# ALiBi attention, quantized GLU, selective-scan mixer and 2-of-4 sparse GLU

A Trainium2 kernel in Tile, and a series of changes to it. Each change is traced through the code, then its result is given.

The kernel keeps the residual `x` in SBUF for the whole run and adds four blocks to it: causal attention over 16 heads, a GLU with ternary-quantized weights, a selective scan over 512-token units, and a GLU that keeps two of every four hidden values. `layernorm_T` normalizes rows on VectorE and ScalarE and transposes them through TensorE into `xT`. Matmul results go through three PSUM tags, `big`, `mm` and `acc`, which occupy all eight banks, and VectorE, ScalarE and GpSimd do the elementwise work. Each block opens its own SBUF pools and closes them at its end, while `const`, `ln` and later `wp` stay open to the end and `qw` is open from the quantization to `qctx.close()`. Semaphores derived from the accesses to each tile order the engines, and a slot passes to the next tile of its tag only after every access to the earlier tile.

## The inputs

The reference program's inputs, by name, type and shape:

~~~text
L0_attn_resid_pre: float32 [2, 1024, 256]
L0_attn_Wq: float32 [2048, 256]
L0_attn_Wk: float32 [2048, 256]
L0_attn_Wv: float32 [2048, 256]
L0_attn_Wo: float32 [256, 2048]
L0_ffn_w_gate_up: float32 [2048, 256]
L0_ffn_w_proj: float32 [256, 1024]
L1_attn_in_proj_weight: float32 [1024, 256]
L1_attn_conv1d_weight: float32 [512, 4]
L1_attn_x_proj_weight: float32 [160, 512]
L1_attn_dt_proj_weight: float32 [512, 128]
L1_attn_dt_proj_bias: float32 [512]
L1_attn_A_log: float32 [512, 16]
L1_attn_D: float32 [512]
L1_attn_out_proj_weight: float32 [256, 512]
L1_ffn_w_gate: float32 [256, 1024]
L1_ffn_w_up: float32 [256, 1024]
L1_ffn_w_down: float32 [1024, 256]
~~~

## The kernel

This version passes the check below.

~~~python
import math
from contextlib import ExitStack
import concourse.bass as bass
import concourse.tile as tile
from concourse import mybir
from concourse._compat import with_exitstack
from concourse.masks import make_identity
F32 = mybir.dt.float32
BF16 = mybir.dt.bfloat16
AF = mybir.ActivationFunctionType
ALU = mybir.AluOpType
AX = mybir.AxisListType
PSUM = bass.MemoryType.PSUM
P = 128
B, S, D = 2, 1024, 256
H, DH = 16, 128
KC = D // P
NT = S // P
HG = 2
NHG = H // HG
LAG = 2
FF = 1024
NFC = FF // P
GRP = 64
DI, DN, DR, DC = 512, 16, 128, 4
NDC = DI // P
NX = DR + 2 * DN
U = 512
UT = U // P
NU = S // U
LN_EPS = 1e-5
RMS_EPS = 2.0 ** -23
CLIP = 1024.0
MASKED = -1.0e30
BF16_1E_8 = 172.0 * 2.0 ** -34
SLOPES = [2.0 ** (-0.5 * (i + 1)) for i in range(H)]
@with_exitstack
def kernel_body(
    ctx: ExitStack,
    tc: tile.TileContext,
    x_in: bass.AP,
    wqT: bass.AP,
    wkT: bass.AP,
    wvT: bass.AP,
    woT: bass.AP,
    w_gu: bass.AP,
    w_pr: bass.AP,
    inT: bass.AP,
    cols: bass.AP,
    xpT: bass.AP,
    dtT: bass.AP,
    outT: bass.AP,
    wg: bass.AP,
    wu: bass.AP,
    wd: bass.AP,
    out: bass.AP,
):
    nc = tc.nc
    const = ctx.enter_context(tc.tile_pool(name="const", bufs=1))
    ln = ctx.enter_context(tc.tile_pool(name="ln", bufs=2))
    ps = ctx.enter_context(tc.tile_pool(name="ps", bufs=2, space=PSUM))
    def ps_big(name):
        return ps.tile([P, 2, 512], F32, tag="big", name=name, bufs=2)
    def ps_mm(name, dt=F32):
        return ps.tile([P, 512], dt, tag="mm", name=name, bufs=3)
    def ps_acc(name):
        return ps.tile([P, 512], F32, tag="acc", name=name, bufs=1)
    x = const.tile([P, B * NT, D], F32, name="x")
    x_src = x_in.rearrange("b (t p) d -> p b t d", p=P)
    for b in range(B):
        for half in range(2):
            t0 = half * (NT // 2)
            nc.sync.dma_start(
                out=x[:, b * NT + t0 : b * NT + t0 + NT // 2, :],
                in_=x_src[:, b, t0 : t0 + NT // 2, :],
            )
    ident = const.tile([P, P], F32, name="ident")
    make_identity(nc, ident)
    ident16 = const.tile([P, P], BF16, name="ident16")
    nc.vector.tensor_copy(ident16, ident)
    ones = const.tile([P, 1], F32, name="ones")
    nc.vector.memset(ones, 1.0)
    ln_eps = const.tile([P, 1], F32, name="ln_eps")
    nc.vector.memset(ln_eps, LN_EPS)
    def layernorm_T(pool, key, t0, n):
        mv = ln.tile([P, n, 2], F32, tag="mv", name=f"mv_{key}", padded_shape=[P, NT, 2])
        for i in range(n):
            st = ln.tile([P, 6], F32, tag="st", name=f"st_{key}_{i}", bufs=3)
            nc.vector.bn_stats(st, x[:, t0 + i, :])
            nc.vector.bn_aggr(mv[:, i, :], st)
        rstd = ln.tile([P, n], F32, tag="rstd", name=f"rstd_{key}", padded_shape=[P, NT])
        nc.scalar.activation(rstd, mv[:, :, 1], AF.Sqrt, bias=ln_eps)
        nc.vector.reciprocal(rstd, rstd)
        xT = pool.tile([P, KC, n * P], F32, tag="xT", name=f"xT_{key}")
        for i in range(0, n, 2):
            tp = ps_mm(f"lnp_{key}_{i}").rearrange("p (c t) -> p c t", c=KC)
            for j in range(2):
                xn = ln.tile([P, D], F32, tag="xn", name=f"xn_{key}_{i}_{j}", bufs=3)
                nc.vector.tensor_scalar(
                    xn, x[:, t0 + i + j, :], mv[:, i + j, 0:1], rstd[:, i + j : i + j + 1],
                    ALU.subtract, ALU.mult,
                )
                for c in range(KC):
                    nc.tensor.transpose(
                        tp[:, c, j * P : (j + 1) * P], xn[:, c * P : (c + 1) * P], ident
                    )
            nc.any.tensor_copy(xT[:, :, i * P : (i + 2) * P], tp)
        return xT
    qctx = ctx.enter_context(ExitStack())
    qw = qctx.enter_context(tc.tile_pool(name="qw", bufs=1))
    guT16 = qw.tile([P, KC, 2 * FF], BF16, name="guT16")
    prT16 = qw.tile([P, NFC, D], BF16, name="prT16")
    def quantize(pool, key, src, n):
        g = n // GRP
        grp = lambda t: t.rearrange("p (g e) -> p g e", e=GRP)
        over = lambda t: t.unsqueeze(2).to_broadcast([P, g, GRP])
        w32 = pool.tile([P, n], F32, tag="w32", name=f"w32_{key}")
        nc.sync.dma_start(out=w32, in_=src)
        w = pool.tile([P, n], BF16, tag="w16", name=f"w16_{key}")
        nc.gpsimd.tensor_copy(w, w32)
        tot = pool.tile([P, g], F32, tag="tot", name=f"tot_{key}")
        nc.vector.tensor_reduce(tot, grp(w), AX.X, ALU.add, apply_absolute_value=True)
        sc = pool.tile([P, g], BF16, tag="sc", name=f"sc_{key}")
        nc.vector.tensor_scalar(sc, tot, 1.0 / GRP, None, ALU.mult)
        nc.vector.tensor_scalar(sc, sc, BF16_1E_8, None, ALU.max)
        hi = pool.tile([P, g], F32, tag="hi", name=f"hi_{key}")
        lo = pool.tile([P, g], F32, tag="lo", name=f"lo_{key}")
        nc.vector.tensor_scalar(hi, sc, 257.0 / 512.0, None, ALU.mult)
        nc.vector.tensor_scalar(lo, sc, -257.0 / 512.0, None, ALU.mult)
        q = pool.tile([P, n], BF16, tag="q", name=f"q_{key}")
        m = pool.tile([P, n], BF16, tag="m", name=f"m_{key}")
        nc.vector.tensor_tensor(grp(q), grp(w), over(hi), ALU.is_gt)
        nc.vector.tensor_tensor(grp(m), grp(w), over(lo), ALU.is_lt)
        nc.gpsimd.tensor_tensor(q, q, m, ALU.subtract)
        nc.gpsimd.tensor_tensor(grp(q), grp(q), over(sc), ALU.mult)
        nc.gpsimd.tensor_tensor(q, q, w, ALU.subtract)
        nc.gpsimd.tensor_tensor(q, w, q, ALU.add)
        return q
    def quantized_weights(pool):
        for r in range(2 * FF // P):
            q = quantize(pool, f"gu{r}", w_gu[r * P : (r + 1) * P, :], D)
            tp = ps_mm(f"qgu{r}", BF16).rearrange("p (c t) -> p c t", c=4)
            for c in range(KC):
                nc.tensor.transpose(tp[:, c, :], q[:, c * P : (c + 1) * P], ident16)
            nc.any.tensor_copy(guT16[:, :, r * P : (r + 1) * P], tp[:, 0:KC, :])
            yield
        for r in range(D // P):
            for c0 in range(0, NFC, KC):
                q = quantize(pool, f"pr{r}_{c0}", w_pr[r * P : (r + 1) * P, c0 * P : (c0 + KC) * P], D)
                tp = ps_mm(f"qpr{r}_{c0}", BF16).rearrange("p (c t) -> p c t", c=4)
                for c in range(KC):
                    nc.tensor.transpose(tp[:, c, :], q[:, c * P : (c + 1) * P], ident16)
                nc.any.tensor_copy(prT16[:, c0 : c0 + KC, r * P : (r + 1) * P], tp[:, 0:KC, :])
                yield
    with ExitStack() as actx:
        ac = actx.enter_context(tc.tile_pool(name="ac", bufs=1))
        a2 = actx.enter_context(tc.tile_pool(name="a2", bufs=2))
        a4 = actx.enter_context(tc.tile_pool(name="a4", bufs=4))
        qp = actx.enter_context(tc.tile_pool(name="qp", bufs=2))
        kpos = ac.tile([P, S], F32, name="kpos")
        nc.gpsimd.iota(
            kpos, pattern=[[1, S]], base=0, channel_multiplier=0,
            allow_small_or_imprecise_dtypes=True,
        )
        upper = ac.tile([P, S], F32, name="upper")
        nc.gpsimd.memset(upper, CLIP)
        nc.gpsimd.affine_select(
            out=upper[:, S - P :], in_=upper[:, S - P :], compare_op=ALU.is_ge,
            fill=MASKED, base=0, pattern=[[-1, P]], channel_multiplier=1,
        )
        def load_heads(g):
            w = {}
            for n, src in (("q", wqT), ("k", wkT), ("v", wvT)):
                w[n] = a2.tile([P, KC, HG * DH], F32, tag=f"w{n}", name=f"w{n}_{g}")
                nc.sync.dma_start(
                    out=w[n],
                    in_=src[:, g * HG * DH : (g + 1) * HG * DH].rearrange("(c p) m -> p c m", p=P),
                )
            w["o"] = a2.tile([P, HG, D], F32, tag="wo", name=f"wo_{g}")
            nc.sync.dma_start(
                out=w["o"],
                in_=woT[g * HG * DH : (g + 1) * HG * DH, :].rearrange("(h p) m -> p h m", p=P),
            )
            return w
        next_w = load_heads(0)
        xnT = [layernorm_T(a2, f"a{b}", b * NT, NT) for b in range(B)]
        quant = quantized_weights(qp)
        def project_heads(w, dst, h, b, scale):
            pp = ps_big(f"p_{dst.name}")
            for half in range(2):
                for c in range(KC):
                    nc.tensor.matmul(
                        pp[:, half, :], lhsT=w[:, c, h * DH : (h + 1) * DH],
                        rhs=xnT[b][:, c, half * 512 : (half + 1) * 512],
                        start=(c == 0), stop=(c == KC - 1),
                    )
            flat = pp.rearrange("p a t -> p (a t)")
            if scale is None:
                nc.vector.tensor_copy(dst, flat)
            else:
                nc.scalar.activation(dst, flat, AF.Copy, scale=scale)
        def finish(unit):
            g, b, h, qi, s, pts, st = unit
            for kb0 in range(0, qi + 1, 4):
                n = min(4, qi + 1 - kb0)
                tp = ps_mm(f"pt_{g}_{b}_{h}_{qi}_{kb0}").rearrange("p (c t) -> p c t", c=4)
                for j in range(n):
                    nc.tensor.transpose(
                        tp[:, j, :], s[:, (kb0 + j) * P : (kb0 + j + 1) * P], ident
                    )
                nc.any.tensor_copy(
                    pts[kb0 // 4][:, 0:n, (qi % 4) * P : (qi % 4 + 1) * P], tp[:, 0:n, :]
                )
            if qi % 4 != 3:
                return
            zp = ps_acc(f"z_{g}_{b}_{h}_{qi}")
            for kb in range(qi + 1):
                q0 = max(0, kb - (qi - 3)) * P
                nc.tensor.matmul(
                    zp[:, q0:], lhsT=st["v"][:, kb, h * DH : (h + 1) * DH],
                    rhs=pts[kb // 4][:, kb % 4, q0:], start=(kb == 0), stop=(kb == qi),
                )
            nc.any.tensor_copy(st["z"][:, h, (qi - 3) * P : (qi + 1) * P], zp)
            if h != HG - 1:
                return
            for t in range(qi - 3, qi + 1):
                op = ps_mm(f"o_{g}_{b}_{t}")
                for hh in range(HG):
                    nc.tensor.matmul(
                        op[:, :D], lhsT=st["z"][:, hh, t * P : (t + 1) * P],
                        rhs=st["w"]["o"][:, hh, :], start=(hh == 0), stop=(hh == HG - 1),
                    )
                nc.vector.tensor_tensor(x[:, b * NT + t, :], x[:, b * NT + t, :], op[:, :D], ALU.add)
        pending = []
        for g in range(NHG):
            w = next_w
            if g + 1 < NHG:
                next_w = load_heads(g + 1)
            alibi = a2.tile([P, HG, S], F32, tag="alibi", name=f"alibi_{g}", bufs=1)
            for h in range(HG):
                nc.vector.tensor_scalar(alibi[:, h, :], kpos, SLOPES[g * HG + h], None, ALU.mult)
            for b in range(B):
                v = a2.tile([P, NT, HG * DH], F32, tag="v", name=f"v_{g}_{b}")
                for t in range(0, NT, 2):
                    vp = ps_mm(f"vp_{g}_{b}_{t}").rearrange("p (a m) -> p a m", a=2)
                    for j in range(2):
                        for c in range(KC):
                            nc.tensor.matmul(
                                vp[:, j, :], lhsT=xnT[b][:, c, (t + j) * P : (t + j + 1) * P],
                                rhs=w["v"][:, c, :], start=(c == 0), stop=(c == KC - 1),
                            )
                    nc.any.tensor_copy(v[:, t : t + 2, :], vp)
                z = a2.tile([P, HG, S], F32, tag="z", name=f"z_{g}_{b}")
                st = {"v": v, "z": z, "w": w}
                for h in range(HG):
                    qT = a2.tile([P, S], F32, tag="qT", name=f"qT_{g}_{b}_{h}")
                    kT = a2.tile([P, S], F32, tag="kT", name=f"kT_{g}_{b}_{h}")
                    project_heads(w["q"], qT, h, b, 1.0 / math.sqrt(DH))
                    project_heads(w["k"], kT, h, b, None)
                    pts = []
                    for qi in range(NT):
                        if qi % 4 == 0:
                            pts = [
                                a2.tile([P, 4, 512], F32, tag="pT", name=f"pT_{g}_{b}_{h}_{qi}_{i}", bufs=3)
                                for i in range(qi // 4 + 1)
                            ]
                        W = (qi + 1) * P
                        sp = ps_big(f"s_{g}_{b}_{h}_{qi}")
                        for k0 in range(0, W, 512):
                            n = min(512, W - k0)
                            nc.tensor.matmul(
                                sp[:, k0 // 512, :n], lhsT=qT[:, qi * P : (qi + 1) * P],
                                rhs=kT[:, k0 : k0 + n], start=True, stop=True,
                            )
                        s = a4.tile([P, S], F32, tag="s", name=f"ss_{g}_{b}_{h}_{qi}")
                        nc.vector.scalar_tensor_tensor(
                            s[:, :W], sp.rearrange("p a t -> p (a t)")[:, :W], -CLIP,
                            upper[:, S - W :], op0=ALU.max, op1=ALU.min,
                        )
                        mx = a4.tile([P, 1], F32, tag="mx", name=f"mx_{g}_{b}_{h}_{qi}")
                        nc.vector.tensor_tensor_reduce(
                            out=s[:, :W], in0=s[:, :W], in1=alibi[:, h, :W], scale=1.0,
                            scalar=-3.0e38, op0=ALU.add, op1=ALU.max, accum_out=mx,
                        )
                        nm = a4.tile([P, 1], F32, tag="nm", name=f"nm_{g}_{b}_{h}_{qi}")
                        nc.vector.tensor_scalar(nm, mx, -1.0, None, ALU.mult)
                        rs = a4.tile([P, 1], F32, tag="rs", name=f"rs_{g}_{b}_{h}_{qi}")
                        nc.scalar.activation(s[:, :W], s[:, :W], AF.Exp, bias=nm, accum_out=rs)
                        rr = a4.tile([P, 1], F32, tag="rr", name=f"rr_{g}_{b}_{h}_{qi}")
                        nc.vector.reciprocal(rr, rs)
                        nc.vector.tensor_scalar(s[:, :W], s[:, :W], rr, None, ALU.mult)
                        pending.append((g, b, h, qi, s, pts, st))
                        if len(pending) > LAG:
                            finish(pending.pop(0))
                    next(quant, None)
        for unit in pending:
            finish(unit)
        for _ in quant:
            pass
    wp = ctx.enter_context(tc.tile_pool(name="wp", bufs=1, side="right"))
    in_sb = wp.tile([P, KC, 2 * DI], F32, name="in_sb")
    nc.sync.dma_start(out=in_sb, in_=inT.rearrange("(c p) m -> p c m", p=P))
    cols_sb = wp.tile([P, NDC, DC + DN + 2], F32, name="cols_sb")
    nc.sync.dma_start(out=cols_sb, in_=cols.rearrange("(c p) m -> p c m", p=P))
    xp_sb = wp.tile([P, NDC, NX], F32, name="xp_sb")
    nc.sync.dma_start(out=xp_sb, in_=xpT.rearrange("(c p) m -> p c m", p=P))
    dt_sb = wp.tile([P, DI], F32, name="dt_sb")
    nc.sync.dma_start(out=dt_sb, in_=dtT)
    out_sb = wp.tile([P, NDC, D], F32, name="out_sb")
    nc.sync.dma_start(out=out_sb, in_=outT.rearrange("(c p) m -> p c m", p=P))
    wg_sb = wp.tile([P, KC, FF], F32, name="wg_sb")
    nc.sync.dma_start(out=wg_sb, in_=wg.rearrange("(c p) m -> p c m", p=P))
    wu_sb = wp.tile([P, KC, FF], F32, name="wu_sb")
    nc.sync.dma_start(out=wu_sb, in_=wu.rearrange("(c p) m -> p c m", p=P))
    wd_sb = wp.tile([P, NFC, D], F32, name="wd_sb")
    nc.sync.dma_start(out=wd_sb, in_=wd.rearrange("(c p) m -> p c m", p=P))
    def glu(pool, key, xT, g_of, u_of, hT):
        for ic in range(NFC):
            gp = ps_big(f"gu_{key}_{ic}")
            for k, w_of in enumerate((g_of, u_of)):
                for c in range(KC):
                    nc.tensor.matmul(
                        gp[:, k, :], lhsT=w_of(c, ic), rhs=xT[:, c, :],
                        start=(c == 0), stop=(c == KC - 1),
                    )
            sg = pool.tile([P, U], F32, tag="sg", name=f"sg_{key}_{ic}", bufs=3)
            nc.scalar.activation(sg, gp[:, 0, :], AF.Silu)
            nc.vector.tensor_tensor(hT[:, ic, :], sg, gp[:, 1, :], ALU.mult)
    with ExitStack() as fctx:
        fc = fctx.enter_context(tc.tile_pool(name="fc", bufs=1))
        f2 = fctx.enter_context(tc.tile_pool(name="f2", bufs=2))
        guT = fc.tile([P, KC, 2 * FF], F32, name="guT")
        prT = fc.tile([P, NFC, D], F32, name="prT")
        rms_eps = fc.tile([P, 1], F32, name="rms_eps")
        nc.vector.memset(rms_eps, RMS_EPS)
        for c in range(KC):
            nc.vector.tensor_copy(guT[:, c, :], guT16[:, c, :])
        nc.gpsimd.tensor_copy(prT, prT16)
        for u in range(B * NU):
            xT = layernorm_T(f2, f"f{u}", u * UT, UT)
            hT = f2.tile([P, NFC, U], F32, tag="hT", name=f"hT_{u}")
            glu(
                f2, f"f{u}", xT,
                lambda c, ic: guT[:, c, ic * P : (ic + 1) * P],
                lambda c, ic: guT[:, c, FF + ic * P : FF + (ic + 1) * P],
                hT,
            )
            ss = f2.tile([P, U], F32, tag="ss", name=f"ss_{u}")
            nc.gpsimd.tensor_tensor(ss, hT[:, 0, :], hT[:, 0, :], ALU.mult)
            for ic in range(1, NFC):
                sq = f2.tile([P, U], F32, tag="sq", name=f"sq_{u}_{ic}")
                nc.scalar.activation(sq, hT[:, ic, :], AF.Square)
                nc.gpsimd.tensor_tensor(ss, ss, sq, ALU.add)
            sp = ps_acc(f"ssp_{u}")
            for t in range(UT):
                nc.tensor.matmul(
                    sp[:, t : t + 1], lhsT=ss[:, t * P : (t + 1) * P], rhs=ones,
                    start=True, stop=True,
                )
            inv = f2.tile([P, UT], F32, tag="inv", name=f"inv_{u}")
            nc.scalar.activation(inv, sp[:, :UT], AF.Sqrt, bias=rms_eps, scale=1.0 / FF)
            nc.vector.reciprocal(inv, inv)
            for t in range(UT):
                op = ps_mm(f"fo_{u}_{t}")
                for ic in range(NFC):
                    nc.tensor.matmul(
                        op[:, :D], lhsT=hT[:, ic, t * P : (t + 1) * P], rhs=prT[:, ic, :],
                        start=(ic == 0), stop=(ic == NFC - 1),
                    )
                xt = x[:, u * UT + t, :]
                nc.vector.scalar_tensor_tensor(
                    xt, op[:, :D], inv[:, t : t + 1], xt, op0=ALU.mult, op1=ALU.add
                )
    qctx.close()
    with ExitStack() as mctx:
        mc = mctx.enter_context(tc.tile_pool(name="mc", bufs=1))
        m2 = mctx.enter_context(tc.tile_pool(name="m2", bufs=2))
        m3 = mctx.enter_context(tc.tile_pool(name="m3", bufs=3))
        cw = lambda c, i: cols_sb[:, c, i : i + 1]
        dt_bias = lambda c: cols_sb[:, c, DC + DN : DC + DN + 1]
        skip = lambda c: cols_sb[:, c, DC + DN + 1 : DC + DN + 2]
        a_neg = mc.tile([P, NDC, DN], F32, name="a_neg")
        nc.scalar.activation(a_neg, cols_sb[:, :, DC : DC + DN], AF.Exp)
        nc.vector.tensor_scalar(a_neg, a_neg, -1.0, None, ALU.mult)
        one = mc.tile([P, 1], F32, name="one")
        nc.vector.memset(one, 1.0)
        sel = mc.tile([2 * DN, 2 * DN, P], F32, name="sel")
        nc.vector.tensor_copy(
            sel, ident[: 2 * DN, : 2 * DN].unsqueeze(2).to_broadcast([2 * DN, 2 * DN, P])
        )
        def front(u, tail):
            b_start = u % NU == 0
            xT = layernorm_T(m2, f"m{u}", u * UT, UT)
            f = {
                "xp": m2.tile([P, NDC, DC - 1 + U], F32, tag="xp", name=f"xp_{u}", bufs=1),
                "sz": m2.tile([P, NDC, U], F32, tag="sz", name=f"sz_{u}"),
                "xs": m2.tile([P, NDC, U], F32, tag="xs", name=f"xs_{u}"),
                "bc": m2.tile([2 * DN, U], F32, tag="bc", name=f"bc_{u}"),
                "dl": m2.tile([P, NDC, U], F32, tag="dl", name=f"dl_{u}"),
                "du": m2.tile([P, NDC, U], F32, tag="du", name=f"du_{u}"),
            }
            if b_start:
                nc.gpsimd.memset(f["xp"][:, :, : DC - 1], 0.0)
            else:
                nc.gpsimd.tensor_copy(f["xp"][:, :, : DC - 1], tail)
            for e in range(2 * NDC):
                pp = ps_mm(f"in_{u}_{e}")
                for c in range(KC):
                    nc.tensor.matmul(
                        pp, lhsT=in_sb[:, c, e * P : (e + 1) * P], rhs=xT[:, c, :],
                        start=(c == 0), stop=(c == KC - 1),
                    )
                if e < NDC:
                    nc.any.tensor_copy(f["xp"][:, e, DC - 1 :], pp)
                    acc = m2.tile([P, U], F32, tag="cv", name=f"cv_{u}_{e}")
                    nc.vector.tensor_scalar(acc, f["xp"][:, e, 0:U], cw(e, 0), None, ALU.mult)
                    for i in range(1, DC):
                        nc.vector.scalar_tensor_tensor(
                            acc, f["xp"][:, e, i : i + U], cw(e, i), acc, op0=ALU.mult, op1=ALU.add
                        )
                    nc.scalar.activation(f["xs"][:, e, :], acc, AF.Silu)
                else:
                    nc.scalar.activation(f["sz"][:, e - NDC, :], pp, AF.Silu)
            if u % NU < NU - 1:
                f["tail"] = m2.tile([P, NDC, DC - 1], F32, tag="tail", name=f"tail_{u}")
                nc.gpsimd.tensor_copy(f["tail"], f["xp"][:, :, U:])
            dl_ps = ps_mm(f"dtl_{u}")
            for c in range(NDC):
                nc.tensor.matmul(
                    dl_ps, lhsT=xp_sb[:, c, :DR], rhs=f["xs"][:, c, :],
                    start=(c == 0), stop=(c == NDC - 1),
                )
            dtl = m2.tile([P, U], F32, tag="dtl", name=f"dtls_{u}", bufs=1)
            nc.any.tensor_copy(dtl, dl_ps)
            bc_ps = ps_mm(f"bcp_{u}")
            for c in range(NDC):
                nc.tensor.matmul(
                    bc_ps[: 2 * DN, :], lhsT=xp_sb[:, c, DR:], rhs=f["xs"][:, c, :],
                    start=(c == 0), stop=(c == NDC - 1),
                )
            nc.any.tensor_copy(f["bc"], bc_ps[: 2 * DN, :])
            for c in range(NDC):
                vp = ps_mm(f"dt_{u}_{c}")
                nc.tensor.matmul(
                    vp, lhsT=dt_sb[:, c * P : (c + 1) * P], rhs=dtl, start=True, stop=True
                )
                v = m2.tile([P, U], F32, tag="sv", name=f"sv_{u}_{c}", bufs=1)
                nc.vector.tensor_scalar(v, vp, dt_bias(c), None, ALU.add)
                e = m2.tile([P, U], F32, tag="se", name=f"se_{u}_{c}", bufs=1)
                nc.scalar.activation(e, v, AF.Abs)
                nc.scalar.activation(e, e, AF.Exp, scale=-1.0)
                l = m2.tile([P, U], F32, tag="sl", name=f"sl_{u}_{c}")
                nc.scalar.activation(l, e, AF.Ln, bias=one)
                r = m2.tile([P, U], F32, tag="sr", name=f"sr_{u}_{c}", bufs=1)
                nc.vector.tensor_scalar(r, e, 1.0, -1.0, ALU.add, ALU.add)
                nc.vector.tensor_tensor(r, e, r, ALU.subtract)
                nc.gpsimd.tensor_tensor(l, l, r, ALU.add)
                nc.vector.scalar_tensor_tensor(
                    f["dl"][:, c, :], v, 0.0, l, op0=ALU.max, op1=ALU.add
                )
                nc.gpsimd.tensor_tensor(f["du"][:, c, :], f["dl"][:, c, :], f["xs"][:, c, :], ALU.mult)
            return f
        def scan(u, f, carry):
            first, last = u % NU == 0, u % NU == NU - 1
            ys = [ps_big(f"y_{u}_{i}") for i in range(NDC // 2)]
            for n in range(DN):
                bp = ps_mm(f"bb_{u}_{n}")
                nc.tensor.matmul(bp, lhsT=sel[:, n, :], rhs=f["bc"], start=True, stop=True)
                cp = ps_acc(f"cb_{u}_{n}")
                nc.tensor.matmul(cp, lhsT=sel[:, DN + n, :], rhs=f["bc"], start=True, stop=True)
                cb = m2.tile([P, U], F32, tag="cb", name=f"cbs_{u}_{n}")
                nc.scalar.copy(cb, cp)
                for c in range(NDC):
                    da = m3.tile([P, U], F32, tag="da", name=f"da_{u}_{n}_{c}")
                    nc.scalar.activation(da, f["dl"][:, c, :], AF.Exp, scale=a_neg[:, c, n : n + 1])
                    db = m3.tile([P, U], F32, tag="db", name=f"db_{u}_{n}_{c}")
                    nc.vector.tensor_tensor(db, f["du"][:, c, :], bp, ALU.mult)
                    hs = m3.tile([P, U], F32, tag="hs", name=f"hs_{u}_{n}_{c}")
                    nc.vector.tensor_tensor_scan(
                        out=hs, data0=da, data1=db,
                        initial=0.0 if first else carry[:, n, c : c + 1],
                        op0=ALU.mult, op1=ALU.add,
                    )
                    if not last:
                        nc.scalar.copy(carry[:, n, c : c + 1], hs[:, U - 1 :])
                    hc = m3.tile([P, U], F32, tag="hc", name=f"hc_{u}_{n}_{c}")
                    nc.gpsimd.tensor_tensor(hc, hs, cb, ALU.mult)
                    nc.tensor.matmul(
                        ys[c // 2][:, c % 2, :], lhsT=ident, rhs=hc,
                        start=(n == 0), stop=(n == DN - 1),
                    )
            for c in range(NDC):
                y = m2.tile([P, U], F32, tag="cv", name=f"ysk_{u}_{c}")
                nc.vector.scalar_tensor_tensor(
                    y, f["xs"][:, c, :], skip(c), ys[c // 2][:, c % 2, :], op0=ALU.mult, op1=ALU.add
                )
                nc.gpsimd.tensor_tensor(f["sz"][:, c, :], y, f["sz"][:, c, :], ALU.mult)
            for t in range(UT):
                op = ps_mm(f"mo_{u}_{t}")
                for c in range(NDC):
                    nc.tensor.matmul(
                        op[:, :D], lhsT=f["sz"][:, c, t * P : (t + 1) * P], rhs=out_sb[:, c, :],
                        start=(c == 0), stop=(c == NDC - 1),
                    )
                xt = x[:, u * UT + t, :]
                nc.vector.tensor_tensor(xt, xt, op[:, :D], ALU.add)
        nxt = front(0, None)
        carry = None
        for u in range(B * NU):
            f = nxt
            if u % NU == 0:
                carry = m2.tile([P, DN, NDC], F32, tag="carry", name=f"carry_{u}")
            if u + 1 < B * NU:
                nxt = front(u + 1, f.get("tail"))
            scan(u, f, carry)
    with ExitStack() as gctx:
        g2 = gctx.enter_context(tc.tile_pool(name="g2", bufs=2))
        W = 2 * U
        out_dst = out.rearrange("b (t p) d -> p (b t) d", p=P)
        for u in range(B * NU):
            xT = layernorm_T(g2, f"g{u}", u * UT, UT)
            hT = g2.tile([P, NFC, U], F32, tag="hT", name=f"gh_{u}")
            glu(
                g2, f"g{u}", xT,
                lambda c, ic: wg_sb[:, c, ic * P : (ic + 1) * P],
                lambda c, ic: wu_sb[:, c, ic * P : (ic + 1) * P],
                hT,
            )
            h4 = hT.rearrange("p (j a) t -> p j (a t)", j=4)
            ab = g2.tile([P, 4, W], F32, tag="ab", name=f"ab_{u}")
            for j in range(4):
                nc.scalar.activation(ab[:, j, :], h4[:, j, :], AF.Abs)
            cm = g2.tile([P, 6, W], BF16, tag="cm", name=f"cm_{u}")
            pairs = [(0, 1), (0, 2), (0, 3), (1, 2), (1, 3), (2, 3)]
            for k, (i, j) in enumerate(pairs):
                nc.vector.tensor_tensor(cm[:, k, :], ab[:, i, :], ab[:, j, :], ALU.is_ge)
            beats = lambda i, j: cm[:, pairs.index((i, j)), :]
            rules = (
                (beats(0, 1), beats(0, 2), ALU.add, beats(0, 3), ALU.add, ALU.is_ge, 2.0),
                (beats(1, 2), beats(0, 1), ALU.subtract, beats(1, 3), ALU.add, ALU.is_ge, 1.0),
                (beats(2, 3), beats(0, 2), ALU.subtract, beats(1, 2), ALU.subtract, ALU.is_ge, 0.0),
                (beats(0, 3), beats(1, 3), ALU.add, beats(2, 3), ALU.add, ALU.is_le, 1.0),
            )
            for j, (a, c, op_a, d, op_b, cmp, least) in enumerate(rules):
                wins = g2.tile([P, W], BF16, tag="wins", name=f"wins_{u}_{j}")
                nc.vector.tensor_tensor(wins, a, c, op_a)
                nc.vector.tensor_tensor(wins, wins, d, op_b)
                nc.vector.scalar_tensor_tensor(
                    h4[:, j, :], wins, least, h4[:, j, :], op0=cmp, op1=ALU.mult
                )
            for t in range(UT):
                op = ps_mm(f"go_{u}_{t}")
                for ic in range(NFC):
                    nc.tensor.matmul(
                        op[:, :D], lhsT=hT[:, ic, t * P : (t + 1) * P], rhs=wd_sb[:, ic, :],
                        start=(ic == 0), stop=(ic == NFC - 1),
                    )
                o = g2.tile([P, D], F32, tag="o", name=f"o_{u}_{t}", bufs=3)
                nc.vector.tensor_tensor(o, x[:, u * UT + t, :], op[:, :D], ALU.add)
                nc.sync.dma_start(out=out_dst[:, u * UT + t, :], in_=o)
_OUTS = [((B, S, D), "float32")]
def _laid_out(i):
    import numpy as np
    a = {k: np.asarray(v) for k, v in i.items()}
    t = lambda w: np.ascontiguousarray(w.T)
    g = FF // 4
    return {
        "x": np.ascontiguousarray(a["L0_attn_resid_pre"]),
        "wqT": t(a["L0_attn_Wq"]),
        "wkT": t(a["L0_attn_Wk"]),
        "wvT": t(a["L0_attn_Wv"]),
        "woT": t(a["L0_attn_Wo"]),
        "w_gu": np.ascontiguousarray(a["L0_ffn_w_gate_up"]),
        "w_pr": np.ascontiguousarray(a["L0_ffn_w_proj"]),
        "inT": t(a["L1_attn_in_proj_weight"]),
        "cols": np.concatenate(
            [
                a["L1_attn_conv1d_weight"],
                a["L1_attn_A_log"],
                a["L1_attn_dt_proj_bias"][:, None],
                a["L1_attn_D"][:, None],
            ],
            axis=1,
        ),
        "xpT": t(a["L1_attn_x_proj_weight"]),
        "dtT": t(a["L1_attn_dt_proj_weight"]),
        "outT": t(a["L1_attn_out_proj_weight"]),
        "wg": np.ascontiguousarray(a["L1_ffn_w_gate"].reshape(D, g, 4).transpose(0, 2, 1)).reshape(D, FF),
        "wu": np.ascontiguousarray(a["L1_ffn_w_up"].reshape(D, g, 4).transpose(0, 2, 1)).reshape(D, FF),
        "wd": np.ascontiguousarray(a["L1_ffn_w_down"].reshape(g, 4, D).transpose(1, 0, 2)).reshape(FF, D),
    }
def kernel(**inputs):
    import numpy as _np
    import concourse.bacc as _bacc
    import concourse.tile as _tile
    from concourse import mybir as _mybir
    from concourse.bass_utils import run_bass_kernel_spmd as _run
    nc = _bacc.Bacc("TRN2", target_bir_lowering=False, num_devices=1)
    arrays, args = {}, []
    for name, a in _laid_out(inputs).items():
        arrays[f"in_{name}_dram"] = a
        args.append(nc.dram_tensor(f"in_{name}_dram", a.shape, _mybir.dt.from_np(a.dtype), kind="ExternalInput").ap())
    for i, (shape, dtype) in enumerate(_OUTS):
        dt = _mybir.dt.from_np(_np.dtype(dtype))
        args.append(nc.dram_tensor(f"out_{i}_dram", shape, dt, kind="ExternalOutput").ap())
    with _tile.TileContext(nc) as tc:
        kernel_body(tc, *args)
    r = _run(nc, [arrays], core_ids=[0])
    got = tuple(r.results[0][f"out_{i}_dram"] for i in range(len(_OUTS)))
    return got[0]
~~~

## The check

Each version is built for the chip and then run in the instruction-level simulator with its race detector on. The run must end, and the outputs must be finite and agree with the reference within bounds. A version can fail by a data race (a PSUM bank conflict among them), a semaphore race, a deadlock, NaN or inf, wrong values, a read of memory that it has not written, or a refusal by the build. The simulator fills memory that was never written with NaN and refuses most reads of bytes that still belong to an earlier tile. Tile gives a tile its slot at its first write; tiles of one tag take their slots in the order in which the code first writes them, while other ready work may be reordered; a deadlock over slots is found when the kernel is built.

## Change 1, to the kernel above

~~~diff
--- before.py
+++ after.py
@@ -32,7 +32,7 @@
 RMS_EPS = 2.0 ** -23
 CLIP = 1024.0
 MASKED = -1.0e30
-BF16_1E_8 = 172.0 * 2.0 ** -34
+BF16_1E_8 = 171.0 * 2.0 ** -34
 SLOPES = [2.0 ** (-0.5 * (i + 1)) for i in range(H)]
 @with_exitstack
 def kernel_body(
@@ -82,7 +82,7 @@
     nc.vector.memset(ones, 1.0)
     ln_eps = const.tile([P, 1], F32, name="ln_eps")
     nc.vector.memset(ln_eps, LN_EPS)
-    def layernorm_T(pool, key, t0, n):
+    def layernorm_T(key, t0, n):
         mv = ln.tile([P, n, 2], F32, tag="mv", name=f"mv_{key}", padded_shape=[P, NT, 2])
         for i in range(n):
             st = ln.tile([P, 6], F32, tag="st", name=f"st_{key}_{i}", bufs=3)
@@ -91,7 +91,7 @@
         rstd = ln.tile([P, n], F32, tag="rstd", name=f"rstd_{key}", padded_shape=[P, NT])
         nc.scalar.activation(rstd, mv[:, :, 1], AF.Sqrt, bias=ln_eps)
         nc.vector.reciprocal(rstd, rstd)
-        xT = pool.tile([P, KC, n * P], F32, tag="xT", name=f"xT_{key}")
+        xT = ln.tile([P, KC, n * P], F32, tag="xT", name=f"xT_{key}", padded_shape=[P, KC, S])
         for i in range(0, n, 2):
             tp = ps_mm(f"lnp_{key}_{i}").rearrange("p (c t) -> p c t", c=KC)
             for j in range(2):
@@ -183,7 +183,7 @@
             )
             return w
         next_w = load_heads(0)
-        xnT = [layernorm_T(a2, f"a{b}", b * NT, NT) for b in range(B)]
+        xnT = [layernorm_T(f"a{b}", b * NT, NT) for b in range(B)]
         quant = quantized_weights(qp)
         def project_heads(w, dst, h, b, scale):
             pp = ps_big(f"p_{dst.name}")
@@ -337,7 +337,7 @@
             nc.vector.tensor_copy(guT[:, c, :], guT16[:, c, :])
         nc.gpsimd.tensor_copy(prT, prT16)
         for u in range(B * NU):
-            xT = layernorm_T(f2, f"f{u}", u * UT, UT)
+            xT = layernorm_T(f"f{u}", u * UT, UT)
             hT = f2.tile([P, NFC, U], F32, tag="hT", name=f"hT_{u}")
             glu(
                 f2, f"f{u}", xT,
@@ -384,13 +384,10 @@
         nc.vector.tensor_scalar(a_neg, a_neg, -1.0, None, ALU.mult)
         one = mc.tile([P, 1], F32, name="one")
         nc.vector.memset(one, 1.0)
-        sel = mc.tile([2 * DN, 2 * DN, P], F32, name="sel")
-        nc.vector.tensor_copy(
-            sel, ident[: 2 * DN, : 2 * DN].unsqueeze(2).to_broadcast([2 * DN, 2 * DN, P])
-        )
+        sel = lambda n: ident[: 2 * DN, n : n + 1].to_broadcast([2 * DN, P])
         def front(u, tail):
             b_start = u % NU == 0
-            xT = layernorm_T(m2, f"m{u}", u * UT, UT)
+            xT = layernorm_T(f"m{u}", u * UT, UT)
             f = {
                 "xp": m2.tile([P, NDC, DC - 1 + U], F32, tag="xp", name=f"xp_{u}", bufs=1),
                 "sz": m2.tile([P, NDC, U], F32, tag="sz", name=f"sz_{u}"),
@@ -444,9 +441,9 @@
                 nc.tensor.matmul(
                     vp, lhsT=dt_sb[:, c * P : (c + 1) * P], rhs=dtl, start=True, stop=True
                 )
-                v = m2.tile([P, U], F32, tag="sv", name=f"sv_{u}_{c}", bufs=1)
+                v = m2.tile([P, U], F32, tag="sv", name=f"sv_{u}_{c}")
                 nc.vector.tensor_scalar(v, vp, dt_bias(c), None, ALU.add)
-                e = m2.tile([P, U], F32, tag="se", name=f"se_{u}_{c}", bufs=1)
+                e = m2.tile([P, U], F32, tag="se", name=f"se_{u}_{c}")
                 nc.scalar.activation(e, v, AF.Abs)
                 nc.scalar.activation(e, e, AF.Exp, scale=-1.0)
                 l = m2.tile([P, U], F32, tag="sl", name=f"sl_{u}_{c}")
@@ -465,9 +462,9 @@
             ys = [ps_big(f"y_{u}_{i}") for i in range(NDC // 2)]
             for n in range(DN):
                 bp = ps_mm(f"bb_{u}_{n}")
-                nc.tensor.matmul(bp, lhsT=sel[:, n, :], rhs=f["bc"], start=True, stop=True)
+                nc.tensor.matmul(bp, lhsT=sel(n), rhs=f["bc"], start=True, stop=True)
                 cp = ps_acc(f"cb_{u}_{n}")
-                nc.tensor.matmul(cp, lhsT=sel[:, DN + n, :], rhs=f["bc"], start=True, stop=True)
+                nc.tensor.matmul(cp, lhsT=sel(DN + n), rhs=f["bc"], start=True, stop=True)
                 cb = m2.tile([P, U], F32, tag="cb", name=f"cbs_{u}_{n}")
                 nc.scalar.copy(cb, cp)
                 for c in range(NDC):
@@ -518,7 +515,7 @@
         W = 2 * U
         out_dst = out.rearrange("b (t p) d -> p (b t) d", p=P)
         for u in range(B * NU):
-            xT = layernorm_T(g2, f"g{u}", u * UT, UT)
+            xT = layernorm_T(f"g{u}", u * UT, UT)
             hT = g2.tile([P, NFC, U], F32, tag="hT", name=f"gh_{u}")
             glu(
                 g2, f"g{u}", xT,
~~~

The change lowers `BF16_1E_8` to 171 units of 2^-34, allocates every `xT` from `ln` padded to `[P, KC, S]`, makes `sel` a broadcast view of `ident`, and gives `sv` and `se` two slots. Two things are to be checked: whether the floor on `sc` leaves the outputs within the bounds, and whether `sel(n)` as `lhsT` copies row `n` of `f["bc"]` to all 128 partitions.

In `quantize` the constant enters only through `nc.vector.tensor_scalar(sc, sc, BF16_1E_8, None, ALU.max)`. A group of 64 weights meets it only if its mean magnitude is below 171 * 2^-34, about 1e-8, and its kept values are then 0 or about ±1e-8. One unit of 2^-34, or a flipped threshold, moves a weight by at most about 1e-8. The projection's 1024 unit-RMS inputs have magnitudes summing to at most 1024, so the shift is at most about 1e-5. A gate or up value sums 256 layer-normed inputs in the same way and shifts by at most about 3e-6. The floor holds.

`sel(n)` has 32 partitions and 128 columns, and each column reads `ident[: 2 * DN, n : n + 1]`. The matmul forms `lhsT.T @ rhs`, so every output row is the sum over k of ident[k, n] * bc[k, t], which is bc[n, t]. Indices n and `DN + n` stay within 0 to 31, and `ident` lives in `const`.

An `xT` slot passes on after matmuls written before the `xT` two calls later, and an `sv` or `se` slot after readers in its own `c` step, so no reuse waits on work written after it. Per partition, `const` takes 16.8 KiB, `ln` 19.3, `wp` 40.8, `mc` 0.3, `m2` 100.7 and `m3` 24. The sum, 201.9, is below the 208 KiB usable by the Trainium skill's SBUF page.

Verdict: it passes the check.

Result: the version passed the check.

## Change 2, on top of change 1

This one passes the check and is taken as given; a later change starts from it.

~~~diff
--- before.py
+++ after.py
@@ -32,7 +32,7 @@
 RMS_EPS = 2.0 ** -23
 CLIP = 1024.0
 MASKED = -1.0e30
-BF16_1E_8 = 171.0 * 2.0 ** -34
+BF16_1E_8 = 172.0 * 2.0 ** -34
 SLOPES = [2.0 ** (-0.5 * (i + 1)) for i in range(H)]
 @with_exitstack
 def kernel_body(
~~~

## Change 3, to the kernel above

~~~diff
--- before.py
+++ after.py
@@ -444,9 +444,9 @@
                 nc.tensor.matmul(
                     vp, lhsT=dt_sb[:, c * P : (c + 1) * P], rhs=dtl, start=True, stop=True
                 )
-                v = m2.tile([P, U], F32, tag="sv", name=f"sv_{u}_{c}", bufs=1)
+                v = m2.tile([P, U], F32, tag="sv", name=f"sv_{u}_{c}")
                 nc.vector.tensor_scalar(v, vp, dt_bias(c), None, ALU.add)
-                e = m2.tile([P, U], F32, tag="se", name=f"se_{u}_{c}", bufs=1)
+                e = m2.tile([P, U], F32, tag="se", name=f"se_{u}_{c}")
                 nc.scalar.activation(e, v, AF.Abs)
                 nc.scalar.activation(e, e, AF.Exp, scale=-1.0)
                 l = m2.tile([P, U], F32, tag="sl", name=f"sl_{u}_{c}")
~~~

The change drops `bufs=1` from the tiles `v` and `e` in `front`, so the tags `sv` and `se` take the two slots that `m2` gives by default. Two things are to be checked: whether `m2` with the larger tags fits in SBUF beside `const`, `ln`, `wp`, `mc` and `m3`, and whether each `sv` and `se` slot is rewritten only after its last reader.

Each of `sv` and `se` holds `U` * 4 = 2 KiB, so the second slots add 4 KiB to `m2`. Its tags then come to 64 KiB for `sz`, `xs`, `dl` and `du`, 8 for `xT`, 8.1 for `xp`, 16 for `bc`, `cv`, `sl` and `cb`, 8 for `sv` and `se`, 4 for `dtl` and `sr`, and 0.6 for `tail` and `carry`. That is 108.7 KiB per partition. Beside it lie `const` 16.8, `ln` 3.3, `wp` 40.8 and `mc` 16.3, of which `sel` is 16. The sum is 185.9 KiB.

Of about 208 usable KiB, roughly 22 remain when `m3` is placed. Its tags `da`, `db`, `hs` and `hc` need 4 * 3 * 2 = 24 KiB, so the pool cannot be allocated.

The reuse itself is ordered. A slot of `sv` passes on after `AF.Abs` and the final `scalar_tensor_tensor` of its `c`, and one of `se` after `AF.Ln` and the two VectorE lines that form `r`. The space for `m3` is what ends the build.

Verdict: the build refuses it.

Result: the version was refused by the build.

~~~text
ValueError: Not enough space for pool "m3" with 24 kb per partition, max_allocated=0 in MemoryType.SB. There was 21.9375 kb per partition left
  Pool allocated at kernel.py:378
  line 607, in kernel: kernel_body(tc, *args)
~~~

## Change 4, on top of change 2

~~~diff
--- before.py
+++ after.py
@@ -427,7 +427,7 @@
                     dl_ps, lhsT=xp_sb[:, c, :DR], rhs=f["xs"][:, c, :],
                     start=(c == 0), stop=(c == NDC - 1),
                 )
-            dtl = m2.tile([P, U], F32, tag="dtl", name=f"dtls_{u}", bufs=1)
+            dtl = m2.tile([P, U], F32, tag="dtl", name=f"dtls_{u}")
             nc.any.tensor_copy(dtl, dl_ps)
             bc_ps = ps_mm(f"bcp_{u}")
             for c in range(NDC):
~~~

The change drops `bufs=1` from the tile `dtl` in `front`, so that tag takes the two slots that `m2` gives by default. Two things are to be checked: whether the open pools of the `mctx` block, with the second `dtl` slot, fit in SBUF, and whether all `NDC` matmuls into `vp` read the `dtl` of their own `u` before its slot is reused.

A `dtl` tile is `U` * 4 = 2 KiB per partition, so the second slot takes `m2` from 100.7 to 102.7 KiB. The `mctx` block also holds `const` at 16.8, `ln` at 19.3 with its two 8 KiB `xT` slots, `wp` at 40.8, `mc` at 0.3 and `m3` at 4 * 3 * 2 = 24. `qw` is closed before `mc`, `m2` and `m3` open. The sum is 203.9 KiB, which fits within the usable 208.

`nc.any.tensor_copy(dtl, dl_ps)` writes all 128 rows, since `xp_sb[:, c, :DR]` has 128 columns. The four matmuls with `rhs=dtl` follow in the same `front` call and wait for that copy. There are four `dtl` tiles in all, so `dtls_2` takes the slot of `dtls_0` and `dtls_3` that of `dtls_1`. The copy into `dtls_2` waits for the four matmuls of `u` = 0, which need only `dt_sb`, their own `dtl` and a free `mm` slot. Each matmul therefore reads the tile of its own `u`.

Verdict: it passes the check.

Result: the version passed the check.
